# A change to a kernel

A Trainium2 kernel in raw Bass. Each change is traced through the code before it is run; then its result is given, and at the end why.

## The inputs

The reference program's inputs, by name, type and shape:

~~~text
x: float32 [4096, 128]
adj: float32 [4096, 4096]
L0_gnn_kernel: float32 [128, 128]
L0_gnn_bias: float32 [128]
L0_gnn_beta: float32 [4096]
L1_gnn_H_v: float32 [128, 1]
L2_gnn_W: float32 [128, 256]
L2_gnn_b: float32 [128]
L3_gnn_Wq: float32 [128, 128]
L3_gnn_bq: float32 [128]
L3_gnn_Wk: float32 [128, 128]
L3_gnn_bk: float32 [128]
L3_gnn_Wv: float32 [128, 128]
L3_gnn_bv: float32 [128]
L3_gnn_Ws: float32 [128, 128]
L3_gnn_bs: float32 [128]
L3_gnn_Wb: float32 [384, 1]
~~~

## The kernel

This version passes the check below. Parts that the changes do not touch are left out, as marked.

~~~python
from contextlib import ExitStack
import numpy as np
import concourse.bass as bass
from concourse import mybir
F32 = mybir.dt.float32
BF16 = mybir.dt.bfloat16
F16 = mybir.dt.float16
I32 = mybir.dt.int32
ALU = mybir.AluOpType
ACT = mybir.ActivationFunctionType
AX = mybir.AxisListType
P = 128
# ... lines 13 to 20 left out
H = 4
C = P // H
NC = N // P
QC = 4
QW = QC * P
HALF = QC // 2
NP = N // QW
QUADS = T * NP
NBUF = 6
# ... lines 30 to 40 left out
FT = 8
# ... lines 42 to 47 left out
SCALE = float(np.float32(1.0) / np.float32(np.sqrt(C)))
def build(nc, x, adj_rows, k0, b0, beta, hv, w2, b2, wq, bq, wkvs, bkvs, wb, out, h1_table, h2_table, kv_table,
          adj_table, mask_table):
    ctx = ExitStack()
    with ctx:
# ... lines 53 to 85 left out
        work = sb("work", [P, 30592])
# ... lines 87 to 100 left out
        stage = sb("stage", [P, NBUF, QC], I32)
        adj_stage = sb("adj_stage", [P, 2, QC], I32)
        node_flat = sb("node_flat", [P, FLAT * QC], I32)
# ... lines 104 to 128 left out
        adj_flat = sb("adj_flat", [P, FLAT * QC], I32)
        pairs = sb("pairs", [P, 2 * NB + 1], I32)
        last_pair = sb("last_pair", [P, 1], I32)
        ring = work[:, 0:4 * 4096].rearrange("p (q m n) -> p q m n", q=NQ, m=MQ)
        selfterm = work[:, 16384:20480].rearrange("p (t f) -> p t f", t=T)
        degp = work[:, 20480:22528].rearrange("p (q n) -> p q n", q=NQ)
        half_sum = work[:, 16384:18432].rearrange("p (m n) -> p m n", m=MQ // 2)
        quarter_sum = work[:, 18432:19456].rearrange("p (m n) -> p m n", m=MQ // 4)
        hbeta = work[:, 19456:19968].rearrange("p (t f) -> p t f", t=TB)
        upd = work[:, 22528:23040].rearrange("p (t f) -> p t f", t=TB)
        inv = work[:, 23040:23044]
        ag = work[:, 29568:30592].rearrange("p (h c n) -> p h c n", h=4, c=HALF)
        onehot = work[:, 23048:27144].bitcast(F16).rearrange("p (b s m) -> p b s m", b=2, s=P)
        coded = work[:, 27144:29192].bitcast(F16).rearrange("p (b v c m) -> p b v c m", b=2, v=2, c=NC)
        quarters = work[:, 29192:29448].rearrange("p (b s) -> p b s", b=2)
        ac = work[:, 0:3072].rearrange("p (b c n) -> p b c n", b=NBUF, c=QC)
        hg1 = work[:, 3072:6168].rearrange("p (b c f) -> p b c f", b=NBUF, c=QC)
        hg2 = work[:, 2048:4096].rearrange("p (b c f) -> p b c f", b=NBUF2, c=QC)
        kvg = work[:, 0:6144].rearrange("p (b c f) -> p b c f", b=NBUF, c=QC)
        neg = work[:, 6168:6680]
# ... lines 149 to 155 stand in the diff
        outT, hmean = (work[:, 15360 + P * n:15360 + P * n + P] for n in range(2))
        sm = work[:, 15616:16384]
        qs = work[:, 16384:17152].rearrange("p (b n) -> p b n", b=NBUF)
        mk = work[:, 17152:18688].bitcast(BF16).rearrange("p (b n) -> p b n", b=NBUF)
        junks = work[:, 24704:24960].rearrange("p (n f) -> p n f", n=2)
        junk = junks[:, 0, :]
        kvrow = work[:, 6656:7680].rearrange("p (b f) -> p b f", b=TB)
        acc = work[:, 25344:29568].rearrange("p (t f) -> p t f", t=T + 1)
        acc3 = work[:, 25344:29700].rearrange("p (t h c) -> p t h c", t=T + 1, h=H)
        fin = work[:, 8704:12800].rearrange("p (v t f) -> p v t f", v=4, t=FT)
        qT = work[:, 20480:24704]
        xr = h_sb
        rden3 = work[:, 29700:29700 + H * T].rearrange("p (t h) -> p t h", h=H)
        zed3 = work[:, 29956:29956 + T]
        xz = h_wide[:, :, P:P + 1]
        prodw = work[:, 6656:7680].rearrange("p (t f) -> p t f", t=FT)
        ps = ctx.enter_context(nc.psum_tensor("ps", [P, 8, 512], F32))
        ld = sem("ld")
        iotas = sem("iotas")
# ... lines 175 to 212 left out
        e_ready = {k: sem(f"e_ready{k}") for k in (1, 3)}
        al_ready = {k: sem(f"al_ready{k}") for k in (1, 3)}
        eT_done = {k: sem(f"eT_done{k}") for k in (1, 3)}
        eT_out = {k: sem(f"eT_out{k}") for k in (1, 3)}
        eT_outd = sem("eT_outd")
        pv_done = {k: sem(f"pv_done{k}") for k in (1, 2, 3)}
        pv_read = {k: sem(f"pv_read{k}") for k in (1, 2, 3)}
        stat_done2 = sem("stat_done2")
        cap_ready = sem("cap_ready")
# ... lines 222 to 226 left out
        kT_out = sem("kT_out")
        s_done = sem("s_done")
        s_read = sem("s_read")
# ... lines 230 to 243 left out
        ln_ready = sem("ln_ready")
        var_ready = sem("var_ready")
        std_ready = sem("std_ready")
        ht_ready = [sem(f"ht_ready{k}") for k in range(4)]
        tr_done, hT_ready, proj_done = sem("tr_done"), sem("hT_ready"), sem("proj_done")
        post_done = {k: sem(f"post_done{k}") for k in (1, 2, 3)}
        x_full = [sem(f"x_full{i}") for i in range(2)]
        hbeta_ready = sem("hbeta_ready")
        link_sum = sem("link_sum")
        slot_full = [sem(f"slot_full{q}") for q in range(NQ)]
        slot_used = [sem(f"slot_used{q}") for q in range(NQ)]
        slot_summed = [sem(f"slot_summed{q}") for q in range(NQ)]
        agg_done = sem("agg_done")
        agg_out = sem("agg_out")
        up_done = sem("up_done")
        up_used = sem("up_used")
        deg_done = sem("deg_done")
        primed = [flag_ready, flag_ready, slot_seen, agg_out, up_used, up_done, deg_done, place_read,
                  list_read, list_read, list_done, list_done, kT_done, kT_out, s_done, s_read,
# ... lines 263 to 269 stand in the diff
        link_up = sem("link_up")
        link_m = sem("link_m")
        link_u = sem("link_u")
        link_w = sem("link_w")
        xs_ready = sem("xs_ready")
        NLD = 15
        def wait(eng, s, value):
            if isinstance(value, int) and value <= 0:
                return
            eng.wait_ge(s, value)
        def settle(eng):
            eng.nop(nofuse=True)
        def each_tile(eng, body, n=T):
            for b in range(TB):
                body(b, b)
            with eng.Fori(1, n // TB) as i:
                for b in range(TB):
                    body(TB * i + b, b)
        def overlapped(eng, head, tail, lead=1, n=T):
# ... lines 289 to 301 left out
        def rows_stored(eng, k, t, b):
            wait(eng, row_stored[b], 4 * T * (k - 1) + 4 * (t - b))
        def wide_row(v):
            return v.rearrange("p (a f) -> p a f", a=1).to_broadcast([P, FT, P])
        class Quad:
            def __init__(self, turn, b, bufs=NBUF):
                self.turn, self.b, self.q, self.bufs = turn + b // bufs, b % bufs, bufs * turn + b, bufs
            def ahead(self, n):
                turn = self.turn + (self.b + n) // self.bufs if (self.b + n) // self.bufs else self.turn
                return Quad(turn, (self.b + n) % self.bufs, self.bufs)
# ... lines 312 to 327 left out
            last = eng.value_load(stepsi[0:1, 1:2], min_val=FIXED + 1, max_val=MOST2)
            with eng.Fori(FIXED, last) as i:
                for b in range(NBUF2):
                    body(Quad(i, b, NBUF2))
            return last
        def first_sparse(eng):
            return eng.value_load(bounds[0:1, DT:DT + 1], min_val=DT, max_val=DT * NP)
        def quad_of_unit(u):
            return -(-(u + 1 - EARLY) // EACH) - 1
        BUFS = {1: NBUF, 2: NBUF2, 3: NBUF}
        def loads_of_layer_1(g, turns):
            return turns + (1 if g.b < NBUF - 1 else 0)
        def adj_loaded(eng, k, g, turns=None):
            parts = {1: 2, 2: 1, 3: 3}[k]
            copied = 16 if k != 2 and g.b < NBUF - 1 else 0
            done = 32 * loads_of_layer_1(g, turns) - copied if k == 3 else 0
            eng.wait_ge(ac_full[k][g.b], 16 * parts * (g.turn + 1) - copied + done)
        def nodes_gathered(eng, k, g, turns=None):
            done = 16 * QC * loads_of_layer_1(g, turns) if k == 3 else 0
# ... lines 347 to 352 stand in the diff
            def __init__(self, dve, s, per, turn=0):
                self.dve, self.s, self.per, self.base, self.n = dve, s, per, per * turn, 0
            def __call__(self, ins):
                self.n += 1
                assert self.n <= self.per
                ins.then_inc(self.s, 1)
                self.dve.wait_ge(self.s, self.base + self.n)
                settle(self.dve)
            def end(self):
                assert self.n == self.per, self.n
        def adj_block(nb, q):
            return adj_rows[bass.ds(nb * (P * T * TB), P * T * TB), :].rearrange(
                "(p m t) n -> p m (t n)", p=P, m=T)[:, q * MQ:(q + 1) * MQ, :]
        @block.sync
        def _(sp):
            block_rows = adj_block
            for i in range(2):
                tiles = slice(T // 2 * i, T // 2 * (i + 1))
                sp.dma_start(x_sb[:, tiles, :], x.rearrange("(t p) f -> p t f", p=P)[:, tiles, :]).then_inc(x_full[i], 16)
# ... lines 372 to 410 left out
            def adj_read(eng, k, q):
                if k == 3:
                    eng.wait_ge(s_read, H * q + 1)
                else:
                    s, n = {1: (lgT_ready, 1), 2: (pv_done[2], 2)}[k]
                    eng.wait_ge(s, q + n)
            def load_adj(k):
                begin = first_sparse(sp) if k == 2 else 0
                bufs = BUFS[k]
                def load_index(g):
                    sp.dma_start(stage[:, g.b, :], node_flat[:, bass.ds(QC * g.q, QC)]).then_inc(ac_full[k][g.b], 16)
                def load(g):
                    q, b = g.q + begin, g.b
                    if k == 3:
                        t = quad_value(sp, quad_tile, q, T)
                        sp.dma_start(mk[:, b, :], mask_table[bass.ds(q * P, P), :]).then_inc(ac_full[k][b], 16)
                        sp.dma_start(qs[:, b, :], qT[:, bass.ds(t * P, P)]).then_inc(ac_full[k][b], 16)
                        return
                    sp.dma_start(ac[:, b, :, :], adj_table[bass.ds(q * P + P, P), :]
                                 .rearrange("p (c n) -> p c n", c=QC)).then_inc(ac_full[k][b], 16)
                def store_mask(g):
                    sp.wait_ge(mk_ready, g.q + 3)
                    settle(sp)
                    sp.dma_start(mask_table[bass.ds(g.q * P, P), :], mk[:, g.b, :]).then_inc(mk_stored[g.b], 16)
# ... lines 435 to 438 left out
                def step(g):
                    adj_read(sp, k, g.q)
                    if k != 2:
                        load_index(g.ahead(bufs - 1))
                    load(g.ahead(bufs - 1))
# ... lines 444 to 449 left out
                if k == 1:
                    end = Quad(steps, 0)
                    sp.wait_ge(mk_ready, end.q + 4)
                    for n in range(NBUF - 1):
                        sp.dma_start(mask_table[bass.ds((end.q + n) * P, P), :], mk[:, 0, :]).then_inc(mk_all, 16)
                    sp.wait_ge(mk_all, 16 * (NBUF - 1))
                    settle(sp)
                for b in range(bufs - 1):
                    adj_loaded(sp, k, Quad(steps, b, bufs), steps)
                    settle(sp)
                return steps
            with sp.Fori(0, 2 * NB) as n:
# ... lines 462 to 464 left out
                end = sp.value_load(pairs[0:1, bass.ds(n + 1, 1)], min_val=1, max_val=QUADS // 2)
                with sp.Fori(first, end) as i:
# ... lines 467 to 495 left out
        def _(pool):
            for s in primed:
# ... lines 498 to 529 left out
            def place_quad(i, n):
# ... lines 531 to 533 left out
                nc.gpsimd.tensor_copy(adj_stage[:, n, :], adj_flat[:, bass.ds(2 * QC * i + QC * n, QC)]).then_inc(adj_staged, 1)
# ... lines 535 to 549 left out
            with pool.Fori(0, 2 * NB) as n:
# ... lines 551 to 553 left out
                end = pool.value_load(pairs[0:1, bass.ds(n + 1, 1)], min_val=1, max_val=QUADS // 2)
                with pool.Fori(first, end) as i:
# ... lines 556 to 560 left out
            def gather_nodes(k):
                rows, table = {1: (hg1, h1_table), 2: (hg2, h2_table), 3: (kvg, kv_table)}[k]
# ... lines 563 to 565 left out
                def place_index(g):
                    nc.gpsimd.tensor_copy(stage[:, g.b, :], node_flat[:, bass.ds(QC * (g.q + begin), QC)]).then_inc(first_staged, 1)
                def gather(g):
                    b = g.b
                    if isinstance(g.q, int) and g.q < firsts[k]:
# ... lines 571 to 573 left out
                    else:
                        adj_loaded(pool, k, g, turns)
                    settle(pool)
                    for c in range(QC):
# ... lines 578 to 580 left out
                def step(g):
                    pool.wait_ge(pv_done[k], g.q + 2)
                    gather(g.ahead(bufs - 1))
# ... lines 584 to 605 left out
        def _(act):
            def normalise(k):
# ... lines 608 to 610 left out
                def relu(t, b):
                    if k in (2, 3):
                        wait(act, tr_done, T * (k - 2) + t - 3)
                    if k == 1:
                        wait(act, mean_done, t - 3)
                        rows_stored(act, k, t, b)
                    to = h_sb[:, t, :] if k == 0 else h_t[:, b, 0:P]
                    nc.scalar.activation(to, x_sb[:, t, :], ACT.Relu, bias=nmean[:, bass.ds(t, 1)],
                                         scale=rstd[:, bass.ds(t, 1)]).then_inc(ht_ready[k], 1)
                def features(t, b):
                    act.wait_ge(tr_done, T * (k - 2) + t + 1)
                    wait(act, proj_done, T * (k - 2) + t - 1)
                    nc.scalar.activation(hT[:, b % 2, :], ps[:, b % 2, 0:P], ACT.Copy).then_inc(hT_ready, 1)
                    if k == 3 and not (isinstance(t, int) and t == 0):
                        queries(t - 1, (b - 1) % TB)
                def queries(t, b):
                    act.wait_ge(proj_done, T * (k - 2) + t + 1)
                    nc.scalar.activation(qT[:, bass.ds(t * P, P)], ps[:, 4 + b % 2, 0:P], ACT.Identity,
                                         bias=bq_sb[:, 0:1]).then_inc(q_out, 1)
# ... lines 630 to 645 left out
            def use_exp():
                nc.scalar.activation(tiny[:, 0:1], ones[:, 0:1], ACT.Exp)
# ... lines 648 to 656 left out
            def see(nb, b, first=False, final=False):
# ... lines 658 to 661 left out
                for t in range(TB):
                    ins = nc.scalar.activation(hbeta[:, t, :], h_sb[:, nb * TB + t, :], ACT.Copy,
                                               scale=beta_sb[:, bass.ds(nb * TB + t, 1)])
# ... lines 665 to 688 left out
            for n in range(BEHIND):
                act.dma_start(adj_table[bass.ds(last * (2 * P) + (n + 1) * P, P), :].rearrange("p (c n) -> p c n", c=QC),
                              zeros[:, :].rearrange("p (a n) -> p a n", a=1).to_broadcast([P, QC, P])).then_inc(adj_pads, 16)
            grown, nbest, alpha, part = (sm[:, 3 + NBUF * n:3 + NBUF * n + NBUF] for n in range(1, 5))
            def exps1(g):
                q, b = g.q, g.b
                act.wait_ge(mx_ready[1], q + 2)
                act.wait_ge(eT_done[1], q + 1)
                act.wait_ge(pv_read[1], q + 1)
                nc.scalar.activation(alpha[:, b:b + 1], grown[:, b:b + 1], ACT.Exp).then_inc(al_ready[1], 1)
                nc.scalar.activation(e1[:, b % 2, :], ps[:, b % 3, :], ACT.Exp, bias=nbest[:, b:b + 1],
                                     accum_out=part[:, b:b + 1]).then_inc(e_ready[1], 1)
            def mask1(g):
                act.wait_ge(mk_free, g.q + 1)
                nc.scalar.activation(mk[:, g.b, :], ps[:, g.b % 3, :], ACT.Relu, bias=half_neg[:, 0:1],
                                     scale=-1.0).then_inc(mk_ready, 1)
            def turned1(g):
                act.wait_ge(eT_done[1], g.q + 2)
                act.wait_ge(pv_done[1], g.q + 1)
                nc.scalar.activation(eT[:, :, g.b % 2, :], ps[:, 3, :].rearrange("p (c n) -> p c n", c=QC),
                                     ACT.Copy).then_inc(eT_out[1], 1)
            def step1(g):
                turned1(g.ahead(1))
                exps1(g.ahead(2))
                mask1(g.ahead(2))
# ... lines 714 to 721 left out
            normalise(2)
            act.wait_ge(slot_full[1], 16 * (NB + 1))
            settle(act)
            for s in range(2, DB * NQ):
                nb, q = s // NQ, s % NQ
                if nb:
                    act.wait_ge(slot_used[q] if q < NQ - 1 else agg_done, NB + nb)
                    settle(act)
                act.dma_start(ring2[:, q, :, :], adj_block(nb, q)).then_inc(slot_full[q], 16)
                if nb and q == NQ - 1:
                    dense_out(nb - 1)
            dense_out(DB - 1)
            normalise(3)
            def keys(g):
                q, b = g.q, g.b
                act.wait_ge(kT_done, q + 2)
                act.wait_ge(s_done, H * q + 1)
                nc.scalar.activation(kT[:, :], ps[:, 0, :], ACT.Copy).then_inc(kT_out, 1)
            grown3, nbest3, alpha3, part3 = (sm[:, NBUF * H * (n + 1):NBUF * H * (n + 2)].rearrange("p (b h) -> p b h", b=NBUF)
# ... lines 741 to 780 stand in the diff
                act.wait_ge(z_ready, i + 1)
                nc.scalar.activation(zeds, zeds, ACT.Exp).then_inc(ez_ready, 1)
            def scale(i):
                act.wait_ge(gate_ready, i + 1)
                for j in range(FT):
                    ins = nc.scalar.activation(fin[:, i, j, :], fin[:, i, j, :], ACT.Copy,
                                               scale=zed3[:, FT * i + j:FT * i + j + 1])
                ins.then_inc(scaled, 1)
            for i in range(GROUPS):
                exps_of(i)
                if i < GROUPS - 1:
                    scale(i)
        @block.vector
        def _(dve):
            def row_stats(k, nb):
                for j in range(TB):
                    ins = nc.vector.bn_stats(stats[:, TB * nb + j, :], x_sb[:, TB * nb + j, :])
                ins.then_inc(stat_done[k], 1)
            def moments(k, count):
# ... lines 800 to 815 left out
                link.end()
                nc.vector.tensor_copy(lnw[:, 0, :], nmean[:, :]).then_inc(ln_ready, 1)
            def node_terms(k):
                def score(t, b):
                    dve.wait_ge(ht_ready[1], t + 1)
                    wait(dve, post_done[1], t)
                    nc.vector.tensor_tensor_reduce(out=junk, in0=h_t[:, b, 0:P], in1=hv_bc[:, :], scale=1.0,
# ... lines 823 to 845 left out
            def place(nb):
# ... lines 847 to 873 left out
                link.end()
# ... lines 875 to 888 left out
            def lists(nb, j):
# ... lines 890 to 892 left out
                place = bass.ds(QC * begin, NC)
# ... lines 894 to 902 left out
                link.end()
            def number_quads():
# ... lines 905 to 929 left out
                link.end()
                nc.vector.tensor_copy(stepsi[:, :], steps[:, :]).then_inc(tables_ready, 1)
                dve.wait_ge(tables_ready, 1)
            def reduce_slot(nb, q):
                dve.wait_ge(slot_full[q], 16 * nb + 16 if not isinstance(nb, int) else 16 * (nb + 1))
# ... lines 935 to 937 left out
                link.end()
# ... lines 939 to 942 left out
            def update(nb):
# ... lines 944 to 957 left out
                link.end()
# ... lines 959 to 1002 left out
            link.end()
# ... lines 1004 to 1015 left out
            link.end()
# ... lines 1017 to 1037 left out
            def logits(g):
                q, b = g.q, g.b
                adj_loaded(dve, 1, g)
                nodes_gathered(dve, 1, g)
                dve.wait_ge(lgT_ready, q + 1)
                wait(dve, lg_done, q - 1)
# ... lines 1044 to 1046 left out
                link.end()
                for c in range(QC):
# ... lines 1049 to 1051 left out
            def maxima(g):
# ... lines 1053 to 1059 left out
                link.end()
                nc.vector.scalar_tensor_tensor(grown[:, b:b + 1], old, capped, best[:, b:b + 1], ALU.min, ALU.subtract)
                nc.vector.tensor_scalar(nbest[:, b:b + 1], best[:, b:b + 1], -1.0, None, ALU.mult).then_inc(mx_ready[1], 1)
            def add_up(g):
# ... lines 1064 to 1067 left out
                dve.wait_ge(e_ready[1], q + 3)
                settle(dve)
                nc.vector.scalar_tensor_tensor(total, total, alpha[:, b:b + 1], part[:, b:b + 1], ALU.mult, ALU.add)
                dve.wait_ge(pv_done[1], q + 3)
                settle(dve)
                nc.vector.scalar_tensor_tensor(acc[:, t, :], acc[:, t, :], alpha[:, b:b + 1], ps[:, 4 + b % 4, 0:P], ALU.mult,
                                               ALU.add).then_inc(pv_read[1], 1)
                dve.wait_ge(pv_read[1], q + 5)
                settle(dve)
            def finish1():
# ... lines 1078 to 1089 left out
                link.end()
            def step1(g):
                logits(g.ahead(4))
                maxima(g.ahead(2))
# ... lines 1094 to 1108 left out
            end = Quad(each_quad(dve, step1), 0)
            dve.wait_ge(e_ready[1], end.q + 4)
            dve.wait_ge(eT_out[1], end.q + 2)
            dve.wait_ge(lg_done, end.q + 4)
            dve.wait_ge(mk_ready, end.q + 4)
# ... lines 1114 to 1118 left out
            def step2(g):
                q, b = g.q, g.b
                t = quad_value(dve, quad_tile, q + begin2, T)
                ahead = g.ahead(NBUF2)
                nodes_gathered(dve, 2, g)
                settle(dve)
                nc.vector.tensor_copy(stage[:, b, :], node_flat[:, bass.ds(QC * (ahead.q + begin2), QC)]).then_inc(staged2, 1)
                dve.wait_ge(pv_done[2], q + 3)
                settle(dve)
                nc.vector.tensor_tensor(acc[:, t, :], acc[:, t, :], ps[:, b, 0:P], ALU.add).then_inc(pv_read[2], 1)
                dve.wait_ge(pv_read[2], q + 3)
# ... lines 1130 to 1133 left out
            link.end()
            for n, rows in enumerate((wkvs_sb, bkvs_bc)):
                ins = nc.vector.tensor_tensor_reduce(out=junks[:, n, :], in0=rows[:, 2 * P:3 * P], in1=wb_bc[:, P:2 * P], scale=1.0,
# ... lines 1137 to 1147 left out
                                        ALU.add).then_inc(dense_read, 1)
            def dense_added(j):
                for nb in range(DB - 1):
                    if j == quad_of_unit(T * nb + T - 1) + 2:
                        add_block(nb)
            sparse_quads(dve, step2, dense_added, lambda: add_block(DB - 1))
            dve.wait_ge(dense_read, DB)
            with dve.Fori(0, T // FT) as i:
                link = Link(dve, link_e[2], 1, i)
                tiles = bass.ds(FT * i, FT)
                xs = x_sb[:, tiles, :]
                link(nc.vector.scalar_tensor_tensor(xs, acc[:, tiles, :], 0.0, xs, ALU.max, ALU.add))
                link.end()
                for j in range(FT):
                    ins = nc.vector.bn_stats(stats[:, FT * i + j, :], x_sb[:, FT * i + j, :])
                ins.then_inc(stat_done2, 1)
            dve.wait_ge(stat_done2, T // FT + 1)
            moments(3, None)
            node_terms(3)
# ... lines 1167 to 1182 stand in the diff
                q, b = g.q, g.b
                dve.wait_ge(s_read, H * q + H + 1)
                settle(dve)
                nc.vector.tensor_tensor(grown3[:, b, :], capped3[:, b, :], best3[:, b, :], ALU.subtract)
                nc.vector.tensor_scalar(nbest3[:, b, :], best3[:, b, :], -SCALE, None, ALU.mult).then_inc(mx_ready[3], 1)
# ... lines 1188 to 1196 stand in the diff
                heads = acc3[:, bass.ds(t, 1), :, :].rearrange("p t h c -> p (t h) c")
                total = heads[:, :, C:C + 1].rearrange("p h a -> p (h a)")
                link = Link(dve, link_u, 1, q)
                dve.wait_ge(al_ready[3], q + 2)
                dve.wait_ge(e_ready[3], H * q + H + 2)
                settle(dve)
                link(nc.vector.tensor_tensor(heads, heads, per_head(alpha3[:, b, :], C + 1), ALU.mult))
                link.end()
                nc.vector.tensor_tensor(total, total, part3[:, b, :], ALU.add)
                dve.wait_ge(o_done, q + 2)
# ... lines 1207 to 1213 stand in the diff
                def out_of(i):
                    return fin[:, i, :, :]
                def zeds(i):
                    return zed3[:, FT * i:FT * i + FT]
                def outputs(i):
                    tiles = slice(FT * i, FT * i + FT)
                    sums = zeds(i).rearrange("p (t a) -> p t a", a=1)
                    link(nc.vector.tensor_tensor(out_of(i).rearrange("p t (c h) -> p t h c", h=H),
                                                 acc3[:, tiles, :, 0:C],
                                                 rden3[:, tiles, :].rearrange("p t (h a) -> p t h a", a=1)
                                                 .to_broadcast([P, FT, H, C]), ALU.mult))
                    link(nc.vector.tensor_tensor(prodw, out_of(i), wide_row(wb_bc[:, 0:P]), ALU.mult))
                    if i:
                        gate_of(i - 1)
                    link(nc.vector.tensor_reduce(zeds(i), prodw, AX.X, ALU.add))
                    nc.vector.tensor_tensor(sums, sums, xz[:, tiles, :], ALU.add).then_inc(z_ready, 1)
                    nc.vector.tensor_tensor(out_of(i), out_of(i), xr[:, tiles, :], ALU.subtract)
                def gate_of(i):
                    dve.wait_ge(ez_ready, i + 1)
                    link(nc.vector.tensor_scalar(zeds(i), zeds(i), 1.0, None, ALU.add))
                    nc.vector.reciprocal(zeds(i), zeds(i)).then_inc(gate_ready, 1)
                def blend(i):
                    tiles = slice(FT * i, FT * i + FT)
                    dve.wait_ge(scaled, i + 1)
                    nc.vector.tensor_tensor(x_sb[:, tiles, :], out_of(i), x_sb[:, tiles, :], ALU.add).then_inc(fin_ready, 1)
                def blend_tiles(i):
                    dve.wait_ge(gate_ready, i + 1)
                    for j in range(FT):
                        t = FT * i + j
                        ins = nc.vector.scalar_tensor_tensor(x_sb[:, t, :], fin[:, i, j, :], zed3[:, t:t + 1], x_sb[:, t, :],
                                                             ALU.mult, ALU.add)
                    ins.then_inc(fin_ready, 1)
                link(nc.vector.reciprocal(rden3, acc3[:, 0:T, :, C:C + 1].rearrange("p t h a -> p t (h a)")))
                dve.wait_ge(xs_ready, GROUPS)
                outputs(0)
                for i in range(1, GROUPS):
                    outputs(i)
                    blend(i - 1)
                gate_of(GROUPS - 1)
# ... lines 1253 to 1262 stand in the diff
            nc.vector.memset(acc3[:, :, :, C:C + 1], 1.0).then_inc(state_reset[3], 1)
            dve.wait_ge(state_reset[3], 3)
            nc.vector.tensor_scalar(capped3[:, 0, :], best3[:, NBUF - 1, :], cap[:, 0:1], None, ALU.min).then_inc(cap_ready, 1)
            nc.vector.memset(qT[:, T * P:(T + 1) * P], 0.0).then_inc(post_done[3], 1)
            dve.wait_ge(post_done[3], T)
            for i in range(GROUPS):
                tiles = slice(FT * i, FT * i + FT)
# ... lines 1270 to 1280 stand in the diff
        def _(pe):
            mm = nc.tensor.matmul
            pe.wait_ge(cst, 5)
            pe.wait_ge(iotas, 13)
            def project(k):
                def add_rows(t, b):
                    pe.wait_ge(ht_ready[1], t + 1)
                    mm(ps[:, 6, 0:P], ones[:, :], h_t[:, b, 0:P], start=isinstance(t, int) and t == 0,
                       stop=False).then_inc(mean_done, 1)
                def turn(t, b):
                    pe.wait_ge(ht_ready[k], t + 1)
                    wait(pe, hT_ready, T * (k - 2) + t - 1)
                    nc.tensor.transpose(ps[:, b % 2, 0:P], h_t[:, b, 0:P], ident[:, :]).then_inc(tr_done, 1)
                def multiply(t, b):
                    pe.wait_ge(hT_ready, T * (k - 2) + t + 1)
                    wait(pe, post_done[k], t - 1)
                    rows, bank = hT[:, b % 2, :], 2 + b % 2
                    if k == 2:
                        ins = mm(ps[:, bank, 0:2 * P], rows, w2_sb[:, :, :].rearrange("p a o -> p (a o)"), start=True, stop=True)
                    else:
                        wait(pe, q_out, t - 1)
                        pe.wait_ge(wb_ready, 1)
                        mm(ps[:, bank, 0:3 * P + 1], rows, wkvs_sb[:, :], start=True, stop=True)
                        ins = mm(ps[:, bank + 2, 0:P], wq_sb[:, :], rows, start=True, stop=True)
# ... lines 1305 to 1309 left out
            def places(nb):
# ... lines 1311 to 1313 left out
                mm(ps[:, 5, 128:256], tri[:, :], flags, start=True, stop=True)
                mm(ps[:, 5, 256:384], ones_b[:, :], flags, start=True, stop=True).then_inc(place_done, 1)
            def a_list(nb, j):
# ... lines 1317 to 1319 left out
                for m in range(T):
                    g = m % 4
                    ins = mm(ps[NC * g:NC * g + NC, 7 if j % 2 else 3, 0:P], coded[:, j % 2, 0, :, m], onehot[:, j % 2, :, m],
                             start=(m < 4), stop=(m >= T - 4))
                ins.then_inc(list_done, 1)
            def fold(nb, j):
                pe.wait_ge(list_out, nb * TB + j + 1)
                mm(ps[:, 7 if j % 2 else 3, P:P + NC], quarters[:, j % 2, :], sel[:, :], start=True, stop=True).then_inc(fold_done, 1)
            def block0(nb, last, before):
# ... lines 1329 to 1331 left out
                for q in range(NQ):
                    pe.wait_ge(slot_full[q], 16 * (nb + 1))
                    for m in range(MQ):
                        if last is None:
                            pe.wait_ge(ht_ready[0], q * MQ + m + 1)
                        ins = mm(ps[:, 0, :], h_sb[:, q * MQ + m, :], ring[:, q, m, :],
# ... lines 1338 to 1340 left out
                    else:
                        pe.wait_ge(hbeta_ready, nb + 1)
                        for j in range(TB):
                            ins = mm(ps[:, 0, j * P:(j + 1) * P], hbeta[:, j, :], ident[:, :], start=False, stop=(j == TB - 1))
# ... lines 1345 to 1358 left out
                for j in range(TB):
                    for q in range(NQ):
                        ins = mm(ps[:, 6, j:j + 1], degp[:, q, j * P:(j + 1) * P], ones[:, 0:1],
# ... lines 1362 to 1367 left out
                for j in range(TB):
                    ins = mm(ps[:, 1, j * P:(j + 1) * P], aggT[:, j * P:(j + 1) * P], k0_sb[:, :], start=True, stop=True)
# ... lines 1370 to 1384 left out
            mm(ps[:, 6, 0:P], zeros[:, :], ident[:, :], start=False, stop=True).then_inc(mean_done, 1)
            for n in range(2):
# ... lines 1387 to 1389 left out
                mm(ps[:, 1, 0:3 * P], ones[:, :], qdiag[:, :, :].rearrange("p c n -> p (c n)"), start=True,
                   stop=True).then_inc(qv_done, 1)
            pe.wait_ge(tables_ready, 1)
            def logits(g):
                q, b = g.q, g.b
                pe.wait_ge(lgT_ready, q + 2)
                wait(pe, mk_ready, q)
                for c in range(QC):
                    ins = nc.tensor.transpose(ps[:, b % 3, c * P:(c + 1) * P], lgT[:, b % 3, c, :], ident[:, :])
                ins.then_inc(lg_done, 1)
            def turn_exps1(g):
                q, b = g.q, g.b
                pe.wait_ge(e_ready[1], q + 3)
                pe.wait_ge(eT_out[1], q + 1)
                for c in range(QC):
                    ins = nc.tensor.transpose(ps[:, 3, c * P:(c + 1) * P], e1[:, b % 2, c * P:(c + 1) * P], ident[:, :])
                ins.then_inc(eT_done[1], 1)
            def weigh1(g):
                q, b = g.q, g.b
                pe.wait_ge(eT_out[1], q + 2)
                pe.wait_ge(pv_read[1], q + 1)
                nodes_gathered(pe, 1, g)
                for c in range(QC):
                    ins = mm(ps[:, 4 + b % 4, 0:P], eT[:, c, b % 2, :], hg1[:, b, c, 0:P], start=(c == 0), stop=(c == QC - 1))
                ins.then_inc(pv_done[1], 1)
            def step1(g):
                turn_exps1(g.ahead(1))
                weigh1(g)
                logits(g.ahead(3))
# ... lines 1419 to 1425 left out
            def neighbours(g):
                q, b = g.q, g.b
                adj_loaded(pe, 2, g)
                nodes_gathered(pe, 2, g)
                pe.wait_ge(pv_read[2], q + 1)
                for c in range(QC):
                    ins = mm(ps[:, b, 0:P], ac[:, b, c, :], hg2[:, b, c, :], start=(c == 0), stop=(c == QC - 1))
                ins.then_inc(pv_done[2], 1)
            def dense(u):
# ... lines 1435 to 1438 left out
                ins = mm(ps[:, 4 + nb, :], h_sb[:, m, :], ring2[:, q, m % MQ, :], start=(m == 0), stop=(m == T - 1))
# ... lines 1440 to 1446 left out
                for j in range(TB):
                    ins = nc.tensor.transpose(ps[:, 7, j * P:(j + 1) * P], aggT2[:, j * P:(j + 1) * P], ident[:, :])
                ins.then_inc(dense_turned, 1)
            def dense_part(j):
                for nb in range(DB - 1):
                    if j == quad_of_unit(T * nb + T - 1) + 2:
                        turn_block(nb)
                for n in range(EACH):
                    dense(EARLY + EACH * j + n)
            for u in range(EARLY):
                dense(u)
            sparse_quads(pe, neighbours, dense_part, lambda: turn_block(DB - 1))
            project(3)
            pe.wait_ge(post_done[3], T)
            def turn_rows(g):
                q, b = g.q, g.b
                nodes_gathered(pe, 3, g, turns3)
                pe.wait_ge(kT_out, q + 1)
# ... lines 1465 to 1476 stand in the diff
                q, b = g.q, g.b
                pe.wait_ge(e_ready[3], H * q + H + 2)
# ... lines 1479 to 1513 stand in the diff
    from concourse.bass_utils import run_bass_kernel_spmd
    i = {n: np.asarray(v) for n, v in inputs.items()}
    blocks = i["adj"].reshape(NB, TB, P, T, P).transpose(0, 4, 3, 1, 2).reshape(ZERO_ROW, P)
    blocks = np.concatenate([blocks, np.zeros((P, P), blocks.dtype)])
    arrays = {
        "x": i["x"], "adj_rows": blocks,
        "k0": i["L0_gnn_kernel"], "b0": i["L0_gnn_bias"], "beta": i["L0_gnn_beta"],
        "hv": i["L1_gnn_H_v"], "w2": np.ascontiguousarray(i["L2_gnn_W"].T), "b2": i["L2_gnn_b"],
        "wq": i["L3_gnn_Wq"], "bq": i["L3_gnn_bq"], "wk": i["L3_gnn_Wk"], "bk": i["L3_gnn_bk"],
        "wv": i["L3_gnn_Wv"], "bv": i["L3_gnn_bv"], "ws": i["L3_gnn_Ws"], "bs": i["L3_gnn_bs"],
        "wb": i["L3_gnn_Wb"],
    }
    nc = bacc.Bacc("TRN2", target_bir_lowering=False, num_devices=1)
    a = {n: nc.dram_tensor("in_" + n, v.shape, mybir.dt.from_np(v.dtype), kind="ExternalInput").ap()
         for n, v in arrays.items()}
    out = nc.dram_tensor("out_x", (N, P), F32, kind="ExternalOutput").ap()
    h1_table, h2_table, kv_table, adj_table = (
        nc.dram_tensor(n, shape, F32, kind="Internal").ap()
# ... lines 1532 to 1538 left out
~~~

## The check

Each version is built for the chip and then run in the instruction-level simulator with its race detector on. The run must end, and the outputs must be finite and agree with the reference within bounds. A version can fail by a data race, a semaphore race, a deadlock, NaN or inf, wrong values, a read of memory that it has not written, or a refusal by the build. The simulator fills memory that was never written with NaN and refuses most reads of bytes that still belong to an earlier tile.

## Change 1, to the kernel above

~~~diff
--- before.py
+++ after.py
@@ -149,7 +149,10 @@
         lgT = work[:, 6680:8216].rearrange("p (b c n) -> p b c n", b=3, c=QC)
         e = work[:, 8704:12800].rearrange("p (b h m) -> p b h m", b=2, h=H)
         e1 = e[:, :, 0, :]
+        e_third = work[:, 18688:20224].rearrange("p (h m) -> p h m", h=H - 1)
+        e_third_last = work[:, 8192:8704]
         eT = work[:, 12800:14848].rearrange("p (c h n) -> p c h n", c=QC, h=H)
+        eT_other = work[:, 6144:8192].rearrange("p (c h n) -> p c h n", c=QC, h=H)
         kT = work[:, 14848:15360]
         ring2 = work[:, 4112:4112 + 4 * 4096].rearrange("p (q m n) -> p q m n", q=NQ, m=MQ)
         aggT2 = work[:, 20496:20496 + BW]
@@ -263,7 +266,7 @@
                   oT_out, o_done, lgT_ready, lg_done, cap_ready, eT_outd, mk_ready, mk_ready] + [mk_free] * NBUF
         for k in (1, 2, 3):
             primed += [pv_done[k], pv_done[k], pv_read[k], pv_read[k], state_reset[k]]
-        primed += [pv_read[1], pv_read[1]]
+        primed += [pv_read[1], pv_read[1], pv_read[3], pv_read[3]]
         for k in (1, 3):
             primed += [mx_ready[k], e_ready[k], e_ready[k], al_ready[k], eT_done[k], eT_out[k]]
         link_ln = sem("link_ln")
@@ -347,6 +350,14 @@
             eng.wait_ge(hg_full[k][g.b], 16 * QC * (g.turn + 1) + done)
         def half_gathered(eng, i, h):
             eng.wait_ge(ag_full[h], 32 * i + (64 if h % 2 else 32))
+        def e_of(g, h):
+            n = g.b % 3
+            if n < 2:
+                return e[:, n, h, :]
+            return e_third[:, h, :] if h < H - 1 else e_third_last
+        def eT_of(g):
+            return eT_other if g.b % 2 else eT
+        turn_place = {1: 0, 0: 1, 3: 2, 2: 3}
         def quad_value(eng, table, q, most):
             return eng.value_load(table[0:1, bass.ds(q, 1)], min_val=0, max_val=most)
         class Link:
@@ -741,40 +752,43 @@
                                              for n in range(1, 5))
             def rescale(g):
                 act.wait_ge(mx_ready[3], g.q + 2)
-                wait(act, pv_read[3], g.q)
+                act.wait_ge(pv_read[3], g.q + 1)
                 nc.scalar.activation(alpha3[:, g.b, :], grown3[:, g.b, :], ACT.Exp, scale=SCALE).then_inc(al_ready[3], 1)
             def exps3(g, heads):
                 q, b = g.q, g.b
                 act.wait_ge(mx_ready[3], q + 2)
-                wait(act, pv_read[3], q)
+                act.wait_ge(pv_read[3], q + 1)
                 for h in heads:
-                    nc.scalar.activation(e[:, b % 2, h, :], e[:, b % 2, h, :], ACT.Exp, bias=nbest3[:, b, h:h + 1],
+                    nc.scalar.activation(e_of(g, h), e_of(g, h), ACT.Exp, bias=nbest3[:, b, h:h + 1],
                                          scale=SCALE, accum_out=part3[:, b, h:h + 1]).then_inc(e_ready[3], 1)
             def turned3(g, c):
-                act.wait_ge(eT_done[3], QC * g.q + c + 2)
-                act.wait_ge(pv_done[3], g.q + 2)
-                nc.scalar.activation(eT[:, c, :, :], ps[:, 5, :].rearrange("p (h n) -> p h n", h=H),
+                act.wait_ge(eT_done[3], QC * g.q + turn_place[c] + 2)
+                act.wait_ge(pv_done[3], g.q + 1)
+                nc.scalar.activation(eT_of(g)[:, c, :, :], ps[:, 5, :].rearrange("p (h n) -> p h n", h=H),
                                      ACT.Copy).then_inc(eT_out[3], 1)
             def outputs3(g):
                 act.wait_ge(pv_done[3], g.q + 3)
                 act.wait_ge(o_done, g.q + 1)
                 nc.scalar.activation(outT[:, :], ps[:, 7, 0:P], ACT.Copy).then_inc(oT_out, 1)
             def step3(g):
+                exps3(g.ahead(1), (0,))
+                rescale(g)
                 turned3(g, 2)
-                exps3(g.ahead(1), (1, 2, 3))
-                rescale(g.ahead(1))
+                exps3(g.ahead(2), (3, 2))
+                turned3(g.ahead(1), 0)
+                keys(g.ahead(4))
+                exps3(g.ahead(2), (1,))
                 outputs3(g)
-                turned3(g.ahead(1), 0)
-                keys(g.ahead(3))
-                exps3(g.ahead(2), (0,))
             use_exp()
             keys(Quad(0, 0))
             keys(Quad(0, 1))
-            exps3(Quad(0, 0), range(H))
-            rescale(Quad(0, 0))
+            exps3(Quad(0, 0), (3, 2))
+            keys(Quad(0, 2))
+            exps3(Quad(0, 0), (1, 0))
+            exps3(Quad(0, 1), (3, 2))
             turned3(Quad(0, 0), 0)
-            keys(Quad(0, 2))
-            exps3(Quad(0, 1), (0,))
+            keys(Quad(0, 3))
+            exps3(Quad(0, 1), (1,))
             each_quad(act, step3)
             def exps_of(i):
                 zeds = zed3[:, FT * i:FT * i + FT]
@@ -1167,16 +1181,16 @@
             best3, grown3, nbest3, alpha3, part3, capped3 = (
                 sm[:, NBUF * H * (n + 1):NBUF * H * (n + 2)].rearrange("p (b h) -> p b h", b=NBUF) for n in range(6))
             per_head = (lambda v, n: v.rearrange("p (h a) -> p h a", a=1).to_broadcast([P, H, n]))
-            def scores(g):
-                q, b = g.q, g.b
-                if not isinstance(q, int):
-                    dve.wait_ge(eT_done[3], QC * q - QC + 1)
-                adj_loaded(dve, 3, g, turns3)
-                dve.wait_ge(cap_ready, q + 2)
-                for h in range(H):
+            def scores(g, heads):
+                q, b = g.q, g.b
+                if 0 in heads:
+                    wait(dve, eT_done[3], QC * q - 2 * QC + 1)
+                    adj_loaded(dve, 3, g, turns3)
+                    dve.wait_ge(cap_ready, q + 2)
+                for h in heads:
                     dve.wait_ge(s_done, H * q + h + 2)
                     settle(dve)
-                    nc.vector.tensor_tensor_reduce(out=e[:, b % 2, h, :], in0=ps[:, 1 + h, :], in1=mk[:, b, :], scale=1.0,
+                    nc.vector.tensor_tensor_reduce(out=e_of(g, h), in0=ps[:, 1 + h, :], in1=mk[:, b, :], scale=1.0,
                                                    scalar=capped3[:, b, h:h + 1], op0=ALU.subtract, op1=ALU.max,
                                                    accum_out=best3[:, b, h:h + 1]).then_inc(s_read, 1)
             def maxima3(g):
@@ -1188,9 +1202,9 @@
                 nc.vector.tensor_scalar(capped3[:, (b + 1) % NBUF, :], best3[:, b, :], cap[:, bass.ds(q + 1, 1)], None,
                                         ALU.min).then_inc(cap_ready, 1)
             def turned3(g, c):
-                dve.wait_ge(eT_done[3], QC * g.q + c + 2)
-                dve.wait_ge(pv_done[3], g.q + 2)
-                nc.vector.tensor_copy(eT[:, c, :, :], ps[:, 6, :].rearrange("p (h n) -> p h n", h=H)).then_inc(eT_outd, 1)
+                dve.wait_ge(eT_done[3], QC * g.q + turn_place[c] + 2)
+                dve.wait_ge(pv_done[3], g.q + 1)
+                nc.vector.tensor_copy(eT_of(g)[:, c, :, :], ps[:, 6, :].rearrange("p (h n) -> p h n", h=H)).then_inc(eT_outd, 1)
             def add_up3(g):
                 q, b = g.q, g.b
                 t = quad_value(dve, quad_tile, q, T)
@@ -1207,7 +1221,7 @@
                 settle(dve)
                 nc.vector.tensor_tensor(heads[:, :, 0:C], heads[:, :, 0:C], ps[:, 7, P:2 * P].rearrange("p (h c) -> p h c", h=H),
                                         ALU.add).then_inc(pv_read[3], 1)
-                dve.wait_ge(pv_read[3], q + 3)
+                dve.wait_ge(pv_read[3], q + 5)
                 settle(dve)
             def finish3():
                 link = Link(dve, link_e[3], FIN_LINKS)
@@ -1253,10 +1267,11 @@
                 blend_tiles(GROUPS - 1)
                 link.end()
             def step3(g):
-                turned3(g, 3)
-                scores(g.ahead(2))
-                maxima3(g.ahead(2))
+                scores(g.ahead(3), (0,))
                 turned3(g.ahead(1), 1)
+                scores(g.ahead(3), (1, 2, 3))
+                turned3(g.ahead(1), 3)
+                maxima3(g.ahead(3))
                 add_up3(g)
             nc.vector.memset(sm[:, NBUF * H:2 * NBUF * H], 0.0)
             dve.wait_ge(state_reset[3], 2)
@@ -1270,11 +1285,17 @@
                 nc.vector.tensor_tensor(x_sb[:, tiles, :], x_sb[:, tiles, :], xr[:, tiles, :], ALU.add).then_inc(xs_ready, 1)
             turns3 = turns_of(dve)
             for b in range(2):
-                scores(Quad(0, b))
+                scores(Quad(0, b), range(H))
                 maxima3(Quad(0, b))
+            scores(Quad(0, 2), (0,))
             turned3(Quad(0, 0), 1)
+            scores(Quad(0, 2), (1, 2, 3))
+            turned3(Quad(0, 0), 3)
+            maxima3(Quad(0, 2))
             end = Quad(each_quad(dve, step3, turns3), 0)
-            dve.wait_ge(e_ready[3], H * end.q + H + 3)
+            dve.wait_ge(e_ready[3], H * end.q + 2 * H + 1)
+            dve.wait_ge(eT_out[3], 2 * end.q + 2)
+            dve.wait_ge(eT_done[3], QC * end.q + QC + 1)
             settle(dve)
             finish3()
         @block.tensor
@@ -1465,12 +1486,13 @@
                 for c in range(QC):
                     ins = nc.tensor.transpose(ps[:, 0, c * P:(c + 1) * P], kvg[:, b, c, 0:P], ident[:, :])
                 ins.then_inc(kT_done, 1)
-            def scores(g):
-                q, b = g.q, g.b
-                adj_loaded(pe, 3, g, turns3)
-                pe.wait_ge(kT_out, q + 2)
-                pe.wait_ge(s_read, H * q + 1)
-                for h in range(H):
+            def scores(g, heads):
+                q, b = g.q, g.b
+                if 0 in heads:
+                    adj_loaded(pe, 3, g, turns3)
+                    pe.wait_ge(kT_out, q + 2)
+                for h in heads:
+                    wait(pe, s_read, H * q + h - 2)
                     rows = slice(C * h, C * h + C)
                     mm(ps[:, 1 + h, :], qs[rows, b, :], kT[rows, :], start=True, stop=True).then_inc(s_done, 1)
             def turn_exps(g, chunks):
@@ -1479,35 +1501,38 @@
                 for c in chunks:
                     pe.wait_ge(eT_outd if c % 2 else eT_out[3], 2 * q + c // 2 + 1)
                     for h in range(H):
-                        ins = nc.tensor.transpose(ps[:, 5 + c % 2, h * P:(h + 1) * P], e[:, b % 2, h, c * P:(c + 1) * P],
+                        ins = nc.tensor.transpose(ps[:, 5 + c % 2, h * P:(h + 1) * P], e_of(g, h)[:, c * P:(c + 1) * P],
                                                   ident[:, :])
                     ins.then_inc(eT_done[3], 1)
             def values(g):
                 q, b = g.q, g.b
-                pe.wait_ge(pv_read[3], q + 2)
+                pe.wait_ge(pv_read[3], q + 4)
                 for c in range(QC):
                     pe.wait_ge(eT_outd if c % 2 else eT_out[3], 2 * q + c // 2 + 2)
                     for h in range(H):
-                        ins = mm(ps[C * h:C * h + C, 7, 0:P], kvg[:, b, c, P + C * h:P + C * h + C], eT[:, c, h, :],
+                        ins = mm(ps[C * h:C * h + C, 7, 0:P], kvg[:, b, c, P + C * h:P + C * h + C], eT_of(g)[:, c, h, :],
                                  start=(c == 0), stop=(c == QC - 1))
                 ins.then_inc(pv_done[3], 1)
             def turn_outputs(g):
                 pe.wait_ge(oT_out, g.q + 2)
-                pe.wait_ge(pv_read[3], g.q + 2)
+                pe.wait_ge(pv_read[3], g.q + 4)
                 nc.tensor.transpose(ps[:, 7, P:2 * P], outT[:, :], ident[:, :]).then_inc(o_done, 1)
             def step3(g):
-                turn_exps(g, (2, 3))
-                scores(g.ahead(2))
+                scores(g.ahead(3), (1, 2, 3))
+                turn_exps(g.ahead(1), (1, 0))
+                turn_rows(g.ahead(4))
                 values(g)
-                turn_exps(g.ahead(1), (0, 1))
-                turn_rows(g.ahead(3))
+                turn_exps(g.ahead(1), (3, 2))
+                scores(g.ahead(4), (0,))
                 turn_outputs(g)
             turns3 = turns_of(pe)
-            for b in range(2):
+            for b in range(3):
                 turn_rows(Quad(0, b))
-                scores(Quad(0, b))
-            turn_rows(Quad(0, 2))
-            turn_exps(Quad(0, 0), (0, 1))
+                scores(Quad(0, b), range(H))
+            turn_exps(Quad(0, 0), (1, 0))
+            turn_rows(Quad(0, 3))
+            turn_exps(Quad(0, 0), (3, 2))
+            scores(Quad(0, 3), (0,))
             each_quad(pe, step3, turns3)
 def kernel(**inputs):
     import concourse.bacc as bacc
~~~

### Trace

1. Hunks in order.
- Views: `e_third` = work 18688:20224, `e_third_last` = 8192:8704, `eT_other` = 6144:8192.
- Priming: `pv_read[3]` goes from 2 to 4.
- Helpers: `e_of` (three score slots by `g.b % 3`), `eT_of` (two by `g.b % 2`), `turn_place`.
- ACT: `rescale`, `exps3`, `turned3` waits; order and prologue of layer 3; `keys` one quad further ahead.
- DVE: `scores(g, heads)` three quads ahead, `turned3`, `add_up3` wait, step, prologue, final waits.
- PE: `scores` split by head (banks 1 to 4), `turn_exps` in chunk order 1, 0, 3, 2 (banks 6, 5), `values`, `turn_outputs` (bank 7), step and prologue.

2. Space. No allocation grows. Layer 3 neighbours: `kvg` 0:6144, `e` 8704:12800, `eT` 12800:14848, `mk` ends at 18688, `qT` starts at 20480. `eT_other` starts where `kvg` ends and stops at 8192, `e_third_last` fills 8192:8704, and `e_third` ends at 20224. No live layer 3 loop buffer is crossed. Older tenants include `ring2` (4112:20496), `lgT`, `neg` and `kvrow` (6656:7680). Could `kvrow` still be read by its store to `kv_table`? The first write to `eT_other` belongs to quad 1, after quad 1 has been gathered from that table and transposed. The pool's wait for the stores is left out, but the gather already depends on it. `ring2` is behind `dense_read, DB` on DVE.

3. Slot parity across turns. NBUF is 6, divisible by 3 and 2, so `b % 3` equals q mod 3 and `b % 2` equals q mod 2, through the wrap 5 to 0.

4. `e_ready[3]`: primed 2. ACT order is q0 heads 3,2,1,0; q1 heads 3,2,1; then in step q head 0 of q+1 and heads 3,2,1 of q+2. All of q is done at 2+4(q+1) = 4q+6, which is `H * q + H + 2` in `turn_exps` and `add_up3`. After all steps the total is 2+7+4·end = 4·end+9, equal to `H * end.q + 2 * H + 1`.

5. `eT_done[3]`: primed 1, chunks 1,0,3,2 give 4q+2, 4q+3, 4q+4, 4q+5. `turn_place` gives 0,1,2,3 in that order, and the wait adds 2. The total 1+4+4·end is the final wait `QC * end.q + QC + 1`. `eT_out[3]`: primed 1, one in the prologue, two per step, so 2·end+2; this matches. `eT_outd`: chunk 1 gives 2q+2, chunk 3 gives 2q+3. PE reuses bank 6 for (q,1) at 2q+1, which is (q-1,3) read, and for (q,3) at 2q+2. Bank 5 has the same arithmetic for chunks 0 and 2.

6. Can a third score slot be overwritten early? DVE waits `eT_done[3]` ≥ 4q-7 before head 0 of quad q. `turn_exps(q-3)` ends at 4(q-3)+5 = 4q-7. For q=3 the value is 5, quad 0 complete. For q=0 and 1 the wait is skipped and for q=2 it is 1, all fresh slots. Later heads follow head 0. Closed.

7. Can `eT_of` be overwritten while `values` reads it? `pv_done[3]` is primed 2, so `values(q)` gives q+3. `turned3(q)` waits q+1, which is `values(q-2)`, the last reader of that buffer. Closed on ACT and DVE.

8. `pv_read[3]`: primed 4, `add_up3(q)` gives q+5, the DVE wait. `values(q)` and `turn_outputs(q)` wait q+4, so `add_up3(q-1)` has left bank 7. ACT waits q+1, so `add_up3(q-4)` is done; `alpha3` and `part3` slots were last read by quad q-6. `maxima3(q+3)` overwrites small slots of q-3, whose readers on ACT were awaited by `add_up3(q-3)`.

9. Scores banks. PE waits `s_read` ≥ 4q+h-2; DVE's read of (q-1,h) gives 4(q-1)+h+2, the same number. Two engines in one bank × quadrant collide according to the Trainium skill's PSUM page; this wait is exact per bank. For q=0, bank 4 was read by `queries`, but `kT_out` ≥ 2 needs `keys(0)`, which follows them on ACT, and that engine's queue is strict FIFO by the same page. `kT`: `keys(q)` waits `s_done` ≥ 4q+1, which is scores(q-1,3), so the single buffer is safe although PE starts (q+4,0) early.

10. Loads. sp reloads slot q-1 of `qs` and `mk` after `s_read` ≥ 4q+1, which is the last head of q-1. Its loads reach end+4, and the use now reaches end+3. Mask padding covers `NBUF - 1` = 5 quads, end to end+4. Pool gathers five ahead as well, and refills `kvg` slot q-1 only after `values(q-1)`.

11. Prologue by hand. ACT runs keys 0 and 1, exps(0;3,2), keys 2. PE `scores(2)` needs `kT_out` ≥ 4 (keys 2) and `s_read` up to 9 (quad 1 read). `turn_exps(0,(1,0))` needs `e_ready` 6, which ACT reaches with exps(0;1,0) before `turned3(0,0)`. DVE reads (2,0), then `turned3(0,1)`. PE `turn_rows(3)` frees keys 3; `turn_exps(0,(3,2))` needs `eT_outd` 2 and `eT_out` 2, both given. PE scores(3,0) needs `s_read` ≥ 10, given by DVE (2,0), and `kT_out` 5 from keys 3. No cycle.

12. Middle step q. PE scores(q+3;1..3) needs only DVE work of step q-1. `turn_exps(q+1,(1,0))` needs ACT's first exps. ACT `turned3(q,2)` needs PE's previous step. DVE's (q+3,0) needs PE's (q+3,0) from the previous step. PE `values(q)` needs `turned3(q,2)`. PE chunk 3 needs DVE chunk 1, chunk 2 needs ACT `turned3(q+1,0)`. ACT `keys(q+4)` needs `turn_rows(q+4)`, before `values`. PE scores(q+4,0) needs those keys and DVE (q+3,0). ACT `outputs3(q)` needs `values(q)`; `add_up3(q)` needs `rescale(q)`, now in the same step (`al_ready` q+2), and `o_done` q+2. Every edge points backwards, so no deadlock.

13. Tail. end.q is a multiple of 6. `fin` covers `e` slots 0 and 1, used by end and end+1; the new final waits cover `turn_exps(end)` and all exps. DVE's end+2 writes go to `e_third` and `e_third_last`. `prodw` lies in `eT_other`, last read by `values(end-1)`, awaited through `o_done`. The `turned3(end, …)` writes go to `eT`, which `finish3` does not use.

14. `maxima3(end+2)` now reads `cap[:, end+3]`, one column further. The width and filling of `cap` are left out, so this is not settled; the result feeds only an unused `capped3` slot.

15. Weighing. All counts match their new constants. The riskiest new access is DVE overwriting a score slot three quads ahead, closed by `wait(dve, eT_done[3], QC * q - 2 * QC + 1)`. The residual doubt is the extra `cap` column. The forecast is a pass.

Verdict before the run: it passes the check (chance of passing: 83 in 100).

### Result

The version passed the check. It also gave the right result on a Trainium2 chip.

## Why change 1 passed

A near version deadlocked:

~~~text
DeadlockException: Deadlock detected!
simulate(): machine quiescent with 17 timeline(s) still parked — deadlock:
  core 0 I-10362: parked on SemWait { wait: SyncWait { sync_type: semaphore, id: 97, ant_name: Some("barrier_Pool_Activation_PE_DVE_SP_release"), wait_mode: sem_ge_imm, wait_value: Some(1), wait_reg: None }, receive_overhead_ns: 12 }
  core 0 I-10368: parked on SemWait { wait: SyncWait { sync_type: semaphore, id: 96, ant_name: Some("barrier_Pool_Activation_PE_DVE_SP_gather"), wait_mode: sem_ge_imm, wait_value: Some(4), wait_reg: None }, receive_overhead_ns: 8 }
[cut]
~~~

From that version to this one (the hunks that bear on the fault; 7 others are left out):

~~~diff
--- before.py
+++ after.py
@@ -1272,10 +1268,10 @@
                 link.end()
             def step3(g):
+                scores(g.ahead(3), (0,))
+                turned3(g.ahead(1), 1)
+                scores(g.ahead(3), (1, 2, 3))
+                turned3(g.ahead(1), 3)
+                maxima3(g.ahead(3))
                 add_up3(g)
-                scores(g.ahead(4), (0,))
-                turned3(g.ahead(2), 1)
-                scores(g.ahead(4), (1, 2, 3))
-                turned3(g.ahead(2), 3)
-                maxima3(g.ahead(4))
             nc.vector.memset(sm[:, NBUF * H:2 * NBUF * H], 0.0)
             dve.wait_ge(state_reset[3], 2)
@@ -1520,7 +1516,9 @@
             def turn_outputs(g):
                 pe.wait_ge(oT_out, g.q + 2)
-                pe.wait_ge(pv_read[3], g.q + 2)
+                pe.wait_ge(pv_read[3], g.q + 4)
                 nc.tensor.transpose(ps[:, 7, P:2 * P], outT[:, :], ident[:, :]).then_inc(o_done, 1)
             def step3(g):
+                scores(g.ahead(3), (1, 2, 3))
+                turn_exps(g.ahead(1), (1, 0))
                 turn_rows(g.ahead(4))
                 values(g)
@@ -1528,6 +1526,4 @@
                 scores(g.ahead(4), (0,))
                 turn_outputs(g)
-                scores(g.ahead(4), (1, 2, 3))
-                turn_exps(g.ahead(2), (1, 0))
             turns3 = turns_of(pe)
             for b in range(3):
@@ -1537,6 +1533,5 @@
             turn_rows(Quad(0, 3))
             turn_exps(Quad(0, 0), (3, 2))
-            scores(Quad(0, 3), range(H))
-            turn_exps(Quad(0, 1), (1, 0))
+            scores(Quad(0, 3), (0,))
             each_quad(pe, step3, turns3)
 def kernel(**inputs):
~~~

The weak place is the last trip, where each engine runs ahead by a fixed number of quads and stops after the same number of steps. DVE's last `turned3(g.ahead(1), 3)` is for quad end and waits for `eT_done[3]` at 4·end+2+2 = 4·end+4. PE's `turn_exps(g.ahead(1), (3, 2))` in that same last step is also for quad end. Primed 1, plus 4 in the prologue and 4 per step, the semaphore reaches 4·end+5, so the wait is met.

The near version moved DVE to `turned3(g.ahead(2), 3)`. On its last step that is quad end+1, waiting for 4·end+8. PE ran only `turn_exps(g.ahead(2), (1, 0))` that far ahead and left chunks 3 and 2 at one quad. Its count stops at 1 + 6 + 4·end = 4·end+7. DVE therefore parks for ever, before `finish3()`, and ACT then has no `z_ready`.

The message shows two timelines parked on the `barrier_Pool_Activation_PE_DVE_SP` semaphores. That likely means engines which finished are waiting for those that never arrive. The printed part does not name the `eT_done[3]` wait. The deciding rule comes from the code: a wait must not exceed all increments ever issued.

The trace in hindsight. The forecast was right. Step 5 decided it with its total for `eT_done[3]`, 4·end+5, helped by the edges of step 12. Neither step set that total against DVE's last `turned3` wait, 4·end+4, which is the margin the near version lost; step 13 treats the tail only for overlaps and final waits. Step 2 (the wait for the `kv_table` stores), step 13 (end a multiple of 6) and step 14 (width of `cap`) rested on left-out lines. The pass settles the `cap` doubt for the simulated run, and the chip gave the right result too.

To carry over. When a software pipeline's lookahead is shifted, compare each engine's largest wait on the last trip with the total the producer ever increments, chunk by chunk: a schedule that flows in the middle can still ask for one part beyond the end.
